# A change to a kernel

A Trainium2 kernel in raw Bass. Each change is traced through the code before it is run; then its result is given, and at the end why.

## The inputs

From the reference program:

~~~python
kernel_name = 'mk_flamingo_gated_d1_seqx_r4_20d72e'
~~~

The reference program's inputs, by name, type and shape:

~~~text
x: float32 [8, 512, 256]
ctx_1024: float32 [8, 64, 256]
mask_Bx1xSxS2_if1: int32 [8, 1, 512, 64]
g_xattn: float32 [1]
g_ffn: float32 [1]
L0_xattn_Wq: float32 [256, 256]
L0_xattn_bq: float32 [256]
L0_xattn_Wo: float32 [256, 256]
L0_xattn_bo: float32 [256]
L0_ffn_kernel: bfloat16 [256, 256]
L0_ffn_input_scale: float32 [1]
L0_ffn_kernel_scale: float32 [1]
L0_ffn_bias: bfloat16 [256]
~~~

## The kernel

This version passes the check below. Parts that the changes do not touch are left out, as marked.

~~~python
from contextlib import ExitStack
import numpy as np
import concourse.bass as bass
from concourse import mybir
ALU = mybir.AluOpType
ACT = mybir.ActivationFunctionType
AX_X = mybir.AxisListType.X
F32 = mybir.dt.float32
F32R = mybir.dt.float32r
BF16 = mybir.dt.bfloat16
FP8 = mybir.dt.float8e4
I32 = mybir.dt.int32
P = 128
MASKED = -(2.0 ** 100)
EPS = 1e-5
FP8_MAX = 240.0
def constants(D, H, KEYS):
# ... lines 18 to 20 left out
    ident = np.eye(P, dtype=np.float32)
    own_head = (row[:, None] // DK == np.arange(P // DK)[None, :]).astype(np.float32)
    own_half = ((np.arange(D)[None, :] // DK) % 2 == row[:, None] // KEYS).astype(np.float32)
    den = np.zeros((P, 2, 2, 2, 8), np.float32)
# ... lines 25 to 29 left out
    shift = np.zeros((P, pairs, 2, KEYS), np.float32)
# ... lines 31 to 37 left out
def build(nc, x, mask, mask_t, ctx_t, ctx_v, wq_t, bq_col, bq_row, wo_t, bo_row, gates, w_ffn, s_in, s_k, bias_row,
          const_f32, const_b16, out):
    B, S, D = x.shape
    KEYS = mask.shape[2]
    H = 16
    DK = D // H
    TILES = S // P
    HALVES = D // P
    HPH = P // DK
    GROUPS = 4
    SHIFT_ROWS = KEYS + 2 * H
# ... lines 49 to 53 left out
    assert (S, D, KEYS, DK, HALVES) == (512, 256, 64, 16, 2) and B % 2 == 0
    with ExitStack() as ctx:
        def sb(name, shape, dt=F32):
            return ctx.enter_context(nc.sbuf_tensor(name, shape, dt))
        def sem(name):
            return ctx.enter_context(nc.semaphore(name))
        cf = sb("cf", [P, P + HPH + D + 64 + 2])
        ident = cf[:, 0:P]
# ... lines 62 to 68 left out
        ones_b = cb[:, 9 * P:10 * P]
# ... lines 70 to 73 left out
        wo_hi = sb("wo_hi", [P, HALVES, D], F32R)
        wo_lo = sb("wo_lo", [P, HALVES, D], F32R)
# ... lines 76 to 90 left out
        ctxT = sb("ctxT", [P, HALVES, B * KEYS])
        kT = sb("kT", [P, HALVES, B * KEYS])
        kT_hi = sb("kT_hi", [P, HALVES, B * KEYS], F32R)
        kT_lo = sb("kT_lo", [P, HALVES, B * KEYS], F32R)
        k_stack = sb("k_stack", [STACK, HALVES, PAIRS_PER_HALF, B * KEYS], F32R)
        minus_half = sb("minus_half", [P, TILES])
        x_all = sb("x_all", [P, B, TILES, D])
        mask_i = [sb(f"mask_i{p}", [P, TILES, KEYS], I32) for p in range(2)]
        mask_ti = [sb(f"mask_ti{p}", [KEYS, S], I32) for p in range(2)]
        ctx2 = [sb(f"ctx2{p}", [P, HALVES, P]) for p in range(2)]
        stats = sb("stats", [P, TILES, 6])
        mv = sb("mv", [P, TILES, 2])
        vare = sb("vare", [P, TILES])
        rstd = sb("rstd", [P, TILES])
        z = sb("z", [P, TILES, D])
        z_hi = sb("z_hi", [P, HALVES, S], F32R)
        z_lo = sb("z_lo", [P, HALVES, S], F32R)
        flag = sb("flag", [P, S], BF16)
        qf = sb("qf", [P, HALVES, S])
# ... lines 110 to 112 left out
        k_hi = sb("k_hi", [P, HALVES, HPH, KEYS], F32R)
        k_pairs = [sb(f"k_pairs{p}", [STACK, HALVES * PAIRS_PER_HALF, 2, KEYS], F32R) for p in range(2)]
        v_blk = [sb(f"v_blk{p}", [P, D]) for p in range(2)]
        mbias = sb("mbias", [P, TILES, KEYS], BF16)
        shift = [sb(f"shift{p}", [SHIFT_ROWS, S], BF16) for p in range(2)]
        negmax = sb("negmax", [P, TILES, H])
        negmax_b = sb("negmax_b", [P, TILES, 2, H], BF16)
        probs = sb("probs", [P, 2 * GROUPS, S])
        pv = [sb(f"pv{p}", [P, HALVES, S]) for p in range(2)]
        den = sb("den", [P, S])
        rden = sb("rden", [P, TILES * H])
        rden_x = sb("rden_x", [P, TILES, HALVES, P])
        att = sb("att", [P, HALVES, S])
        att_hi = sb("att_hi", [P, HALVES, S], F32R)
        att_lo = sb("att_lo", [P, HALVES, S], F32R)
        wf_f, wf_c = (att[:, m].rearrange("p (k d) -> p k d", k=HALVES) for m in range(2))
        wf_e = pv[1][:, 0].rearrange("p (k d) -> p k d", k=HALVES)
        stats2 = sb("stats2", [P, TILES, 6])
        mv2 = sb("mv2", [P, TILES, 2])
        vare2 = sb("vare2", [P, TILES])
        rstd2 = sb("rstd2", [P, TILES])
        u = sb("u", [P, TILES, D], BF16)
        u8 = sb("u8", [P, HALVES, S], FP8)
        y = sb("y", [P, TILES, D], BF16)
        yb = sb("yb", [P, TILES, D], BF16)
        score = [ctx.enter_context(nc.psum_tensor(f"score{s}", [P, 2 * S], F32)) for s in range(2)]
        pv_ps = ctx.enter_context(nc.psum_tensor("pv_ps", [P, S], F32))
        den_ps = ctx.enter_context(nc.psum_tensor("den_ps", [P, S], F32))
        front_ps = ctx.enter_context(nc.psum_tensor("front_ps", [P, S], F32))
        rear_ps = ctx.enter_context(nc.psum_tensor("rear_ps", [P, S], F32))
# ... lines 143 to 148 stand in the diff
        c_loaded = sem("c_loaded")
        w_loaded = sem("w_loaded")
        x_loaded = [sem(f"x_loaded{b}") for b in range(2)]
        x_rest_loaded = sem("x_rest_loaded")
        m_loaded = [sem(f"m_loaded{p}") for p in range(2)]
# ... lines 154 to 170 left out
        stats_done = sem("stats_done")
        mv_done = sem("mv_done")
        vare_done = sem("vare_done")
        rstd_done = sem("rstd_done")
        z_ready = sem("z_ready")
# ... lines 176 to 179 left out
        mt_ready = sem("mt_ready")
        masked_counted = sem("masked_counted")
        flag_ready = sem("flag_ready")
# ... lines 183 to 195 left out
        shift_ready = sem("shift_ready")
# ... lines 197 to 200 left out
        den_copied = sem("den_copied")
        dent_done = sem("dent_done")
        rden_ready = sem("rden_ready")
        rdenx_ready = sem("rdenx_ready")
        rdent_done = sem("rdent_done")
        att_ready = sem("att_ready")
        atthi_ready = sem("atthi_ready")
        attlo_ready = sem("attlo_ready")
        wo_done = sem("wo_done")
        x1_ready = sem("x1_ready")
        stats2_done = sem("stats2_done")
        mv2_done = sem("mv2_done")
        vare2_done = sem("vare2_done")
        rstd2_done = sem("rstd2_done")
        u_ready = sem("u_ready")
        ut_done = sem("ut_done")
        u8_ready = sem("u8_ready")
        y_done = sem("y_done")
        y_ready = sem("y_ready")
        yb_ready = sem("yb_ready")
# ... lines 221 to 224 left out
        def wait(eng, s, n):
            if not (isinstance(n, int) and n <= 0):
                eng.wait_ge(s, n)
        def wait_all(eng, first, *rest):
            rest = [(s, n) for s, n in rest if not (isinstance(n, int) and n <= 0)]
            for _, n in rest:
                if not isinstance(n, int):
# ... lines 232 to 235 left out
        def all_iterations(eng, iteration):
            def plain(i):
                iteration(i, i % 2, ahead=i + 2 < B, front=0 <= i + 1 < B, current=0 <= i < B, rear=0 <= i - 1 < B,
# ... lines 239 to 241 left out
            with eng.Fori(0, (B - 4) // 2) as k:
                for h in range(2):
                    iteration(2 * k + (2 + h), h, ahead=True, front=True, current=True, rear=True, tail=True)
# ... lines 245 to 250 left out
        def _(sp):
# ... lines 252 to 267 left out
            def next_loads(b, k, p):
                wait_all(sp, (c_loaded, 16 * C_LOADS), (m_loaded[p], 48 * k), (mb_ready, b - 1), (mt_ready, b - 1),
                         (v_done, b - 1))
                batch_loads(bass.ds(b, 1), p)
            sp.dma_start(x_all[:, 0], x[0].rearrange("(t p) d -> p t d", p=P)).then_inc(x_loaded[0], 16)
# ... lines 273 to 282 left out
            sp.dma_start(x_all[:, 1], x[1].rearrange("(t p) d -> p t d", p=P)).then_inc(x_loaded[1], 16)
# ... lines 284 to 289 left out
            sp.dma_start(x_all[:, 2:B], x[2:B].rearrange("b (t p) d -> p b t d", p=P)).then_inc(x_rest_loaded, 16)
            def iteration(i, half, h, load):
                stack_q(i + 1)
                if load:
                    next_loads(i + 3, half + 1, h)
# ... lines 295 to 302 left out
            sp.dma_start(out[B - 2].rearrange("(t p) d -> p t d", p=P), x_all[:, B - 2]).then_inc(stored, 16)
            for h in range(2):
                sp.wait_ge(out_ready, 2 * B - 1 + h)
                sp.dma_start(out[B - 1, 2 * h * P:2 * (h + 1) * P].rearrange("(t p) d -> p t d", p=P),
                             x_all[:, B - 1, 2 * h:2 * h + 2]).then_inc(stored, 16)
            sp.wait_ge(stored, 16 * (B + 1))
        @block.gpsimd
        def _(pool):
            pool.memset(minus_half[:], -0.5)
# ... lines 312 to 314 left out
            def mask_bias(f, p):
                wait_all(pool, (half_ready, 1), (m_loaded[p], masks_of(f, p)),
                         (a_done, 4 * f))
                pool.tensor_scalar(mbias[:], mask_i[p][:], 0.0, MASKED, ALU.is_equal, ALU.mult).then_inc(mb_ready, 1)
            def mask_bias_by_key(e, p):
                wait_all(pool, (half_ready, 1), (m_loaded[p], masks_of(e, p)),
                         (b_done, 4 * e - 4))
                pool.tensor_scalar(shift[p][0:KEYS, :], mask_ti[p][:], 0.0, MASKED, ALU.is_equal,
                                   ALU.mult).then_inc(mt_ready, 1)
            def inverse_deviation(b, agg, first, result, first_done, result_done, agg_done, free):
                wait_all(pool, (half_ready, 1), (agg_done, b + 1),
                         (free, b))
                pool.tensor_scalar(first[:], agg[:, :, 1], EPS, None, ALU.add).then_inc(first_done, 1)
                wait(pool, first_done, b + 1)
                pool.tensor_tensor(result[:], first[:], minus_half[:], ALU.pow).then_inc(result_done, 1)
            def block_keys(f):
                if isinstance(f, int) and f == 0:
                    wait(pool, kt_ready, 2)
                wait(pool, a_done, 4 * f)
                shape = (P, HPH, KEYS)
                for m in range(HALVES):
                    ins = pool.tensor_tensor(k_hi[:, m],
                                             kT[:, m, bass.ds(f * KEYS, KEYS)].unsqueeze(1).broadcast_to(shape),
                                             own_head.unsqueeze(2).broadcast_to(shape), ALU.mult)
                ins.then_inc(khi_ready, 1)
            def q_low(f, m):
                wait(pool, qhi_ready, 2 * f + m + 1)
                wait(pool, q_staged, STAGED * f)
                pool.tensor_tensor(q_lo[:, m], qf[:, m], q_hi[:, m].bitcast(F32), ALU.subtract).then_inc(qlo_ready, 1)
            def att_low(r, m):
                wait(pool, atthi_ready, 2 * r + m + 1)
                pool.tensor_tensor(att_lo[:, m], att[:, m], att_hi[:, m].bitcast(F32), ALU.subtract).then_inc(attlo_ready, 1)
# ... lines 347 to 353 left out
                for n, part in enumerate((bo_part[0], bo_part[1], bo_rest)):
                    pool.tensor_copy(bo_rows[32 * n:32 * n + 1], part[32 * n:32 * n + 1]).then_inc(bo_ready, 1)
                    pool.wait_ge(bo_ready, n + 1)
            def iteration(i, pc, ahead, front, current, rear, tail):
                is_first = isinstance(i, int) and i == -2
# ... lines 359 to 364 stand in the diff
                    inverse_deviation(t, mv2, vare2, rstd2, vare2_done, rstd2_done, mv2_done, u_ready)
                if front:
                    block_keys(f)
# ... lines 368 to 377 stand in the diff
                if rear:
                    att_low(r, 0)
                    att_low(r, 1)
            all_iterations(pool, iteration)
# ... lines 382 to 392 stand in the diff
            nc.scalar.activation(wq_hi[:], wq[:], ACT.Copy).then_inc(wqhi_ready, 1)
            act.wait_ge(kt_ready, 2)
            nc.scalar.activation(kT_hi[:], kT[:], ACT.Copy).then_inc(kthi_ready, 1)
            def z_high(f, m):
                wait(act, zt_done, 2 * f + m + 1)
                wait(act, q_done, 2 * f)
                nc.scalar.activation(z_hi[:, m], front_ps[:, :], ACT.Copy).then_inc(zhi_ready, 1)
            def q_high(f, m):
# ... lines 401 to 403 left out
                nc.scalar.activation(q_hi[:, m], qf[:, m], ACT.Copy).then_inc(qhi_ready, 1)
# ... lines 405 to 409 left out
            def key_pairs(f, p):
                if isinstance(f, int) and f == 0:
                    act.wait_ge(k_staged, STAGED)
                wait(act, b_done, 4 * f - 4)
                for h in range(2):
                    ins = nc.scalar.activation(
                        k_pairs[p][:, :, h],
                        k_stack[:, :, :, bass.ds(f * KEYS, KEYS)].rearrange("p m j n -> p (m j) n").bitcast(F32),
                        ACT.Copy, scale=own_in_pair[:, h:h + 1])
                ins.then_inc(kpairs_ready, 1)
            def den_copy(c):
                wait(act, pv_done, 4 * c + 4)
                wait(act, dent_done, c)
                nc.scalar.activation(den[:], den_ps[:, :], ACT.Copy).then_inc(den_copied, 1)
            def spread_reciprocals(r):
                wait(act, rden_ready, r + 1)
                nc.scalar.activation(rden_x[:].rearrange("p t m (h e) -> p (t m h) e", e=DK),
                                     rden[:].unsqueeze(2).broadcast_to((P, TILES * H, DK)),
                                     ACT.Copy).then_inc(rdenx_ready, 1)
            def u_quantise(t):
                wait_all(act, (scales_ready, 1), (ut_done, t + 1))
                nc.scalar.activation(u8[:], rear_b.rearrange("p (m s) -> p m s", m=HALVES), ACT.Copy,
                                     scale=sc[:, 3:4], saturate=False).then_inc(u8_ready, 1)
            def shift_copy(f, p):
                wait(act, nmt_done, f + 1)
                wait(act, b_done, 4 * f - 4)
                nc.scalar.activation(shift[p][KEYS:SHIFT_ROWS, :], front_b[KEYS:SHIFT_ROWS, 0:S],
                                     ACT.Copy).then_inc(shift_ready, 1)
            def pv_copy(c, p, m):
                wait(act, pv_done, 4 * c + 2 * m + 2)
                wait(act, att_ready, 2 * c - 2)
                nc.scalar.activation(pv[p][:, m], pv_ps[:, :], ACT.Copy).then_inc(pv_copied, 1)
            def att_high(r, m):
                wait(act, att_ready, 2 * r + m + 1)
                nc.scalar.activation(att_hi[:, m], att[:, m], ACT.Copy).then_inc(atthi_ready, 1)
            def store(t):
                wait(act, out_ready, 2 * t + 2)
                act.dma_start(out[bass.ds(t, 1)].rearrange("a (n p) d -> p a n d", p=P),
                              x_all[:, bass.ds(t, 1)]).then_inc(stored, 16)
            def y_scale(t, h):
                wait(act, y_done, 2 * t + h + 1)
                nc.scalar.activation(y[:, 2 * h:2 * h + 2], rear_ps[:, :].rearrange("p (a d) -> p a d", a=2), ACT.Copy,
                                     scale=sc[:, 4:5]).then_inc(y_ready, 1)
            def iteration(i, pc, ahead, front, current, rear, tail):
                is_first = isinstance(i, int) and i == -2
# ... lines 455 to 460 stand in the diff
                    act.wait_ge(w_loaded, 16 * W_LOADS)
                    nc.scalar.activation(tgate[:], gate[:], ACT.Tanh).then_inc(tanh_ready, 1)
                    nc.scalar.activation(wo_hi[:], wo[:], ACT.Copy).then_inc(wohi_ready, 1)
                if front:
                    z_high(f, 0)
# ... lines 466 to 468 left out
                if front:
                    z_high(f, 1)
                if rear:
                    spread_reciprocals(r)
# ... lines 473 to 476 left out
                if front:
                    q_high(f, 0)
                if current:
                    pv_copy(c, pc, 0)
# ... lines 481 to 484 left out
                if front:
# ... lines 486 to 488 left out
                if front:
                    key_pairs(f, pf)
                if current:
                    pv_copy(c, pc, 1)
                    den_copy(c)
# ... lines 494 to 509 stand in the diff
                nc.scalar.activation(u8[:, :, 2 * h * P:2 * (h + 1) * P],
# ... lines 511 to 516 stand in the diff
        def _(dve):
            def split_projection():
                dve.wait_ge(wqhi_ready, 1)
                nc.vector.tensor_tensor(wq_lo[:], wq[:], wq_hi[:].bitcast(F32), ALU.subtract).then_inc(wqlo_ready, 1)
                for m in range(HALVES):
                    dve.wait_ge(kt_done, m + 1)
                    nc.vector.tensor_scalar(kT[:, m], score[0][:, m * S:(m + 1) * S], bq[:, m:m + 1], None,
                                            ALU.add).then_inc(kt_ready, 1)
# ... lines 525 to 527 left out
            def prepare_scales():
                dve.wait_ge(tanh_ready, 1)
                dve.wait_ge(wohi_ready, 1)
                nc.vector.tensor_tensor(wo_lo[:], wo[:], wo_hi[:].bitcast(F32), ALU.subtract).then_inc(wolo_ready, 1)
                nc.vector.reciprocal(sc[:, 0:2], scale_in[:]).then_inc(wf_step, 1)
                dve.wait_ge(wf_step, 1)
                nc.vector.tensor_scalar(sc[:, 5:6], sc[:, 0:1], sc[:, 0:1], None, ALU.mult).then_inc(wf_step, 1)
                nc.vector.tensor_scalar(sc[:, 8:9], scale_in[:, 0:1], scale_in[:, 1:2], None, ALU.mult)
# ... lines 536 to 538 left out
                nc.vector.tensor_scalar(sc[:, 6:7], sc[:, 2:3], -0.5, 1.0, ALU.mult, ALU.add)
                nc.vector.tensor_scalar(sc[:, 7:8], sc[:, 2:3], 1.0, None, ALU.add).then_inc(wf_step, 1)
                dve.wait_ge(wf_step, 4)
                nc.vector.tensor_scalar(sc[:, 3:4], sc[:, 0:1], sc[:, 6:7], None, ALU.mult)
                nc.vector.tensor_scalar(sc[:, 4:5], sc[:, 8:9], sc[:, 7:8], None, ALU.mult).then_inc(scales_ready, 1)
            def prepare_ffn():
                nc.vector.tensor_scalar(wf_f, wf[:], sc[:, 1:2], None, ALU.mult).then_inc(wf_step, 1)
                dve.wait_ge(wf_step, 5)
                nc.vector.tensor_scalar(wf_c, wf_f, FP8_MAX, -FP8_MAX, ALU.min, ALU.max)
                nc.vector.tensor_scalar(wf_8h[:], wf_f, 0.5, None, ALU.mult, saturate=False).then_inc(wf_step, 1)
                dve.wait_ge(wf_step, 6)
                nc.vector.tensor_copy(wf_8[:], wf_c, saturate=False)
                nc.vector.tensor_scalar(wf_f, wf_8h[:], 2.0, None, ALU.mult).then_inc(wf_step, 1)
# ... lines 552 to 554 left out
                nc.vector.scalar_tensor_tensor(wf_e.rearrange("p a b -> p (a b)"), wf_c.rearrange("p a b -> p (a b)"),
                                               -2.0, wf_f.rearrange("p a b -> p (a b)"), ALU.mult,
                                               ALU.add).then_inc(wf_step, 1)
                dve.wait_ge(wf_step, 9)
                nc.vector.tensor_tensor(wf_q[:], wf_8[:], wf_e, ALU.add).then_inc(wfq_ready, 1)
            def layer_norm_stats(b, st, agg, first_done, second_done):
                for n in range(TILES):
                    ins = nc.vector.bn_stats(st[:, n], x_all[:, bass.ds(b, 1), n].rearrange("p a d -> p (a d)"))
                ins.then_inc(first_done, 1)
                wait_all(dve, (x_loaded[0], 16), (first_done, b + 1))
                for n in range(TILES):
                    ins = nc.vector.bn_aggr(agg[:, n], st[:, n])
                ins.then_inc(second_done, 1)
            def first_stats(e):
                if isinstance(e, int) and e < 2:
# ... lines 570 to 572 left out
                layer_norm_stats(e, stats, mv, stats_done, mv_done)
            def first_norm(e):
                wait(dve, rstd_done, e + 1)
                wait(dve, zt_done, 2 * e)
                for n in range(TILES):
# ... lines 578 to 586 stand in the diff
                wait(dve, q_done, 2 * f)
                nc.vector.tensor_tensor(z_lo[:, m], front_ps[:, :], z_hi[:, m].bitcast(F32),
                                        ALU.subtract).then_inc(zlo_ready, 1)
            def q_float(f, m):
                wait(dve, q_done, 2 * f + m + 1)
                wait(dve, flag_ready, f + 1)
                wait(dve, qlo_ready, 2 * f)
                nc.vector.scalar_tensor_tensor(qf[:, m], front_ps[:, :], bq[:, m:m + 1], flag[:], ALU.add,
                                               ALU.mult).then_inc(qf_ready, 1)
            def block_values(f, p):
                wait(dve, v_done, f + 1)
                wait(dve, pv_done, 4 * f - 4)
                nc.vector.tensor_tensor(v_blk[p][:], front_ps[:, 0:D], own_half, ALU.mult).then_inc(vblk_ready, 1)
# ... lines 600 to 610 left out
            def reciprocals(r, ps):
                wait(dve, dent_done, r + 1)
                src = ps.rearrange("p (t a b m h e) -> p t a b m h e", t=TILES, a=2, b=2, m=2, h=2)
                dst = rden[:].rearrange("p (t m a b h) -> p t m a b h", t=TILES, m=2, a=2, b=2)
                for a in range(2):
                    for m in range(HALVES):
                        ins = nc.vector.reciprocal(dst[:, :, m, a], src[:, :, 1 - a, :, m, :, 0])
                ins.then_inc(rden_ready, 1)
            def attend(r, p, m, ps):
                wait(dve, rdent_done, 2 * r + m + 1)
                nc.vector.tensor_tensor(att[:, m], ps, pv[p][:, m], ALU.mult).then_inc(att_ready, 1)
            def residual(r, h, ps):
                wait(dve, wo_done, 2 * r + h + 1)
                xb = x_all[:, bass.ds(r, 1), 2 * h:2 * h + 2].rearrange("p a t d -> p (a t d)")
                nc.vector.scalar_tensor_tensor(xb, ps, tgate[:, 0:1], xb, ALU.mult,
                                               ALU.add).then_inc(x1_ready, 1)
            def second_norm(t):
                wait(dve, rstd2_done, t + 1)
                for n in range(TILES):
                    ins = nc.vector.tensor_scalar(u[:, n], x_all[:, bass.ds(t, 1), n].rearrange("p a d -> p (a d)"),
                                                  mv2[:, n, 0:1], rstd2[:, n:n + 1], ALU.subtract, ALU.mult)
                ins.then_inc(u_ready, 1)
            def add_bias(t, h):
                wait(dve, y_ready, 2 * t + h + 1)
                nc.vector.tensor_tensor(yb[:, 2 * h:2 * h + 2], y[:, 2 * h:2 * h + 2],
                                        bias_b[:].unsqueeze(1).broadcast_to((P, 2, D)), ALU.add).then_inc(yb_ready, 1)
            def output(t, h):
                wait(dve, yb_ready, 2 * t + h + 1)
                xb = x_all[:, bass.ds(t, 1), 2 * h:2 * h + 2].rearrange("p a t d -> p (a t d)")
                nc.vector.scalar_tensor_tensor(xb, yb[:, 2 * h:2 * h + 2].rearrange("p t d -> p (t d)"), tgate[:, 1:2],
                                               xb, ALU.mult, ALU.add).then_inc(out_ready, 1)
            def iteration(i, pc, ahead, front, current, rear, tail):
                is_first = isinstance(i, int) and i == -2
# ... lines 644 to 649 stand in the diff
                    first_stats(e)
                    dve.wait_ge(wq_loaded, 16)
# ... lines 652 to 660 stand in the diff
                    second_norm(t)
                if front:
                    z_low(f, 1)
                if is_second:
                    prepare_scales()
                if is_third:
                    prepare_ffn()
                if front:
                    q_float(f, 0)
                if later:
                    first_stats(e)
                if front:
                    q_float(f, 1)
                if later:
                    first_norm(e)
                if tail:
                    add_bias(t, 0)
                    output(t, 0)
                if front:
                    block_values(f, pf)
                if tail:
                    add_bias(t, 1)
                    output(t, 1)
                if rear:
                    attend(r, pf, 0, rear_ps[:, :])
                    attend(r, pf, 1, rear_ps[:, :])
# ... lines 687 to 738 stand in the diff
            pe.wait_ge(wq_loaded, 16)
            pe.wait_ge(ctx_loaded, 16)
            for m in range(HALVES):
                for k in range(HALVES):
# ... lines 743 to 761 stand in the diff
                for t in range(TILES):
                    ins = nc.tensor.transpose(front_ps[:, t * P:(t + 1) * P], z[:, t, m * P:(m + 1) * P], ident)
                ins.then_inc(zt_done, 1)
            def q_project(f, m):
                wait(pe, zlo_ready, 2 * f + 2)
                if m == 1:
                    wait(pe, qf_ready, 2 * f + 1)
                if isinstance(f, int) and f == 0 and m == 0:
                    pe.wait_ge(wqlo_ready, 1)
                steps = [(a, b, k) for k in range(HALVES) for a, b in ((wq_hi, z_hi), (wq_lo, z_hi), (wq_hi, z_lo))]
                for n, (a, b, k) in enumerate(steps):
                    ins = mm(front_ps[:, :], a[:, k, m * P:(m + 1) * P], b[:, k], start=(n == 0),
                             stop=(n == len(steps) - 1))
                ins.then_inc(q_done, 1)
            def v_project(f, p):
                wait(pe, qf_ready, 2 * f + 2)
                wait(pe, m_loaded[p], masks_of(f, p))
                if isinstance(f, int) and f == 0:
                    wait(pe, half_ready, 1)
                for k in range(HALVES):
                    mm(front_ps[:, 0:D], ctx2[p][:, k], wq[:, k], start=(k == 0), stop=False)
                ins = mm(front_ps[:, 0:D], ones_line[:], bq_line[:], start=False, stop=True)
                ins.then_inc(v_done, 1)
            def scores_by_query(f, p, t):
# ... lines 786 to 788 left out
                if t < 2:
                    wait(pe, exp_done, 4 * f - 1 + t)
                    if isinstance(f, int) and f == 0 and t == 0:
# ... lines 792 to 794 left out
                for m in range(HALVES):
                    dst = score[t % 2][:, m * S:(m + 1) * S]
                    mm(dst, q_hi[:, m, t * P:(t + 1) * P], k_hi[:, m].rearrange("p h j -> p (h j)"), start=True,
                       stop=False)
                    ins = mm(dst, ident_b, mbias[:, t].unsqueeze(1).broadcast_to((P, HPH, KEYS)), start=False, stop=True)
                ins.then_inc(a_done, 1)
            def negmax_transpose(f, ahead):
                wait(pe, nm_ready, f + 1)
                if ahead:
                    wait(pe, flag_ready, f + 2)
                else:
                    wait(pe, vblk_ready, f + 1)
                for t in range(TILES):
                    ins = nc.tensor.transpose(front_b[KEYS:SHIFT_ROWS, t * P:(t + 1) * P],
                                              negmax_b[:, t].rearrange("p a h -> p (a h)"), ident_b)
                ins.then_inc(nmt_done, 1)
            def scores_by_key(c, p, g):
                wait(pe, q_staged, STAGED * (c + 1))
                wait(pe, kpairs_ready, c + 1)
                wait(pe, shift_ready, c + 1)
# ... lines 815 to 818 left out
                for n in range(2):
# ... lines 820 to 822 left out
                    mm(dst, k_pairs[p][:, pair].rearrange("p h j -> p (h j)"), q_stack[:, m, j], start=True, stop=False)
                    ins = mm(dst, shift_w[0:SHIFT_ROWS, pair], shift[p][:], start=False, stop=True)
                ins.then_inc(b_done, 1)
            def weigh_values(c, p, g):
                wait(pe, exp_done, 4 * c + g + 1)
                wait(pe, vblk_ready, c + 1)
                if g == 0:
                    wait(pe, den_copied, c)
                if g % 2 == 0:
                    wait(pe, pv_copied, 2 * c + g // 2)
                for n in range(2):
                    pair = 2 * g + n
                    m, j = divmod(pair, 4)
                    mm(pv_ps[32 * j:32 * j + 32, :], v_blk[p][:, 32 * pair:32 * pair + 32], probs[:, pair], start=True,
                       stop=True)
                for n in range(2):
# ... lines 839 to 841 left out
                    ins = mm(den_ps[32 * jd:32 * jd + 32, :], den_w[:, m], probs[:, pair], start=(m == 0), stop=(m == 1))
                ins.then_inc(pv_done, 1)
            def den_transpose(r):
                wait(pe, den_copied, r + 1)
                wait(pe, x1_ready, 2 * r)
# ... lines 847 to 852 stand in the diff
                    wait(pe, y_ready, 2 * r)
                if m == 1:
                    wait(pe, att_ready, 2 * r + 1)
                for t in range(TILES):
                    ins = nc.tensor.transpose(rear_ps[:, t * P:(t + 1) * P], rden_x[:, t, m], ident)
                ins.then_inc(rdent_done, 1)
            def out_project(r, h, banks=None):
                wait(pe, attlo_ready, 2 * r + 2)
                if isinstance(r, int) and r == 0 and h == 0:
                    pe.wait_ge(wolo_ready, 1)
                    pe.wait_ge(bo_ready, 3)
                if h == 1 and not banks:
# ... lines 865 to 872 stand in the diff
                ins.then_inc(wo_done, 1)
            def u_transpose(r, rear):
                wait(pe, u_ready, r + 1)
                if rear:
                    wait(pe, rden_ready, r + 2)
                else:
                    wait(pe, x1_ready, 2 * r + 2)
                for m in range(HALVES):
                    for t in range(TILES):
                        ins = nc.tensor.transpose(rear_b[:, m * S + t * P:m * S + (t + 1) * P],
                                                  u[:, t, m * P:(m + 1) * P], ident_b)
                ins.then_inc(ut_done, 1)
            def ffn(r, h):
                if h == 0:
                    wait_all(pe, (wfq_ready, 1), (u8_ready, r + 1))
                else:
                    wait_all(pe, (wfq_ready, 1), (y_ready, 2 * r + 1))
                for t in (2 * h, 2 * h + 1):
                    for m in range(HALVES):
                        ins = mm(rear_ps[:, (t % 2) * D:(t % 2 + 1) * D], u8[:, m, t * P:(t + 1) * P], wf_q[:, m],
# ... lines 893 to 898 stand in the diff
                    z_transpose(f, 0)
                if current:
                    scores_by_key(c, pc, 0)
                if rear:
                    den_transpose(r)
                if current:
                    scores_by_key(c, pc, 1)
                if front:
                    z_transpose(f, 1)
                if current:
                    weigh_values(c, pc, 0)
                    scores_by_key(c, pc, 2)
                if tail:
                    u_transpose(t, rear)
                if front:
                    q_project(f, 0)
                if current:
                    weigh_values(c, pc, 1)
                if tail:
                    ffn(t, 0)
                if current:
                    scores_by_key(c, pc, 3)
                if front:
                    q_project(f, 1)
                if tail:
                    ffn(t, 1)
                if current:
                    weigh_values(c, pc, 2)
                if front:
                    v_project(f, pf)
                if rear:
                    rden_transpose(r, 0)
                if current:
                    weigh_values(c, pc, 3)
                if rear:
                    rden_transpose(r, 1)
# ... lines 935 to 971 stand in the diff
                pe.wait_ge(u_ready, B + h)
                for m in range(HALVES):
                    for t in (2 * h, 2 * h + 1):
                        ins = nc.tensor.transpose(last_u[h][:, m * S + t * P:m * S + (t + 1) * P],
                                                  u[:, t, m * P:(m + 1) * P], ident_b)
                ins.then_inc(ut_done, 1)
            for h in range(2):
                pe.wait_ge(u8_ready, B + h)
                pe.wait_ge(rden_ready, B)
                for t in (2 * h, 2 * h + 1):
                    for m in range(HALVES):
                        ins = mm(last_y[h][:, (t % 2) * D:(t % 2 + 1) * D], u8[:, m, t * P:(t + 1) * P], wf_q[:, m],
# ... lines 984 to 1027 left out
~~~

## The check

Each version is built for the chip and then run in the instruction-level simulator with its race detector on. The run must end, and the outputs must be finite and agree with the reference within bounds. A version can fail by a data race, a semaphore race, a deadlock, NaN or inf, wrong values, a read of memory that it has not written, or a refusal by the build. The simulator fills memory that was never written with NaN and refuses most reads of bytes that still belong to an earlier tile.

## Change 1, to the kernel above

~~~diff
--- before.py
+++ after.py
@@ -143,6 +143,7 @@
         front_b = front_ps[:, :].bitcast(BF16)
         rear_b = rear_ps[:, :].bitcast(BF16)
         last_den, last_rden, last_wo = front_ps[:, :], (score[0][:, 0:S], score[0][:, S:2 * S]), (score[1][:, 0:S], score[1][:, S:2 * S])
+        last_att, last_att_hi, last_att_lo = qf, z_hi, z_lo
         last_u, last_y = (pv_ps[:, :].bitcast(BF16), rear_b), (den_ps[:, :], front_ps[:, :])
         wq_loaded = sem("wq_loaded")
         ctx_loaded = sem("ctx_loaded")
@@ -359,6 +360,8 @@
                 is_second = isinstance(i, int) and i == -1
                 is_third = isinstance(i, int) and i == 0
                 later = ahead and not (isinstance(i, int) and i == -2)
+                is_last = isinstance(i, int) and i == B - 1
+                inner_rear = rear and not is_last
                 f, r, e, t = i + 1, i - 1, i + 2, i - 2
                 pf = 1 - pc
                 if tail:
@@ -368,10 +371,13 @@
                     mask_bias(f, pf)
                 if is_second:
                     split_bo()
-                if ahead:
+                if is_first:
                     inverse_deviation(e, mv, vare, rstd, vare_done, rstd_done, mv_done, z_ready)
                 if front:
                     q_low(f, 0)
+                if later:
+                    inverse_deviation(e, mv, vare, rstd, vare_done, rstd_done, mv_done, z_ready)
+                if front:
                     q_low(f, 1)
                 if ahead:
                     mask_bias_by_key(e, pc)
@@ -382,11 +388,10 @@
             inverse_deviation(B - 2, mv2, vare2, rstd2, vare2_done, rstd2_done, mv2_done, u_ready)
             for h in range(2):
                 half = slice(2 * h, 2 * h + 2)
-                pool.wait_ge(mv2_done, B + h)
-                pool.wait_ge(u_ready, B - 1)
-                pool.tensor_scalar(vare2[:, half], mv2[:, half, 1], EPS, None, ALU.add).then_inc(vare2_done, 1)
-                pool.wait_ge(vare2_done, B + h)
-                pool.tensor_tensor(rstd2[:, half], vare2[:, half], minus_half[:, half], ALU.pow).then_inc(rstd2_done, 1)
+                pool.wait_ge(mv_done, B + h + 1)
+                pool.tensor_scalar(vare[:, half], mv[:, half, 1], EPS, None, ALU.add).then_inc(vare_done, 1)
+                pool.wait_ge(vare_done, B + h + 1)
+                pool.tensor_tensor(rstd[:, half], vare[:, half], minus_half[:, half], ALU.pow).then_inc(rstd_done, 1)
         @block.scalar
         def _(act):
             act.wait_ge(wq_loaded, 16)
@@ -455,6 +460,8 @@
                 is_second = isinstance(i, int) and i == -1
                 is_third = isinstance(i, int) and i == 0
                 later = ahead and not (isinstance(i, int) and i == -2)
+                is_last = isinstance(i, int) and i == B - 1
+                inner_rear = rear and not is_last
                 c, f, r, t = i, i + 1, i - 1, i - 2
                 pf = 1 - pc
                 if is_second:
@@ -494,16 +501,18 @@
                 if rear:
                     att_high(r, 0)
                     att_high(r, 1)
+                if is_last:
+                    spread_reciprocals(B - 1)
                 if front:
                     shift_copy(f, pf)
                 if tail:
                     store(t)
             all_iterations(act, iteration)
-            spread_reciprocals(B - 1)
+            for m in range(HALVES):
+                act.wait_ge(att_ready, 2 * B - 1 + m)
+                nc.scalar.activation(last_att_hi[:, m], last_att[:, m], ACT.Copy).then_inc(atthi_ready, 1)
             u_quantise(B - 2)
-            att_high(B - 1, 0)
             y_scale(B - 2, 0)
-            att_high(B - 1, 1)
             y_scale(B - 2, 1)
             for h in range(2):
                 act.wait_ge(ut_done, B + h)
@@ -511,6 +520,7 @@
                                      last_u[h].rearrange("p (m s) -> p m s", m=HALVES)[:, :, 2 * h * P:2 * (h + 1) * P],
                                      ACT.Copy, scale=sc[:, 3:4], saturate=False).then_inc(u8_ready, 1)
                 act.wait_ge(y_done, 2 * B - 1 + h)
+                act.wait_ge(yb_ready, 2 * B - 2)
                 nc.scalar.activation(y[:, 2 * h:2 * h + 2], last_y[h].rearrange("p (a d) -> p a d", a=2), ACT.Copy,
                                      scale=sc[:, 4:5]).then_inc(y_ready, 1)
         @block.vector
@@ -578,9 +588,9 @@
                     ins = nc.vector.tensor_scalar(z[:, n], x_all[:, bass.ds(e, 1), n].rearrange("p a d -> p (a d)"),
                                                   mv[:, n, 0:1], rstd[:, n:n + 1], ALU.subtract, ALU.mult)
                 ins.then_inc(z_ready, 1)
-            def unmasked_flag(e):
+            def unmasked_flag(e, bank):
                 wait(dve, masked_counted, e + 1)
-                nc.vector.tensor_scalar(flag[:], front_ps[:, :], KEYS * MASKED, None,
+                nc.vector.tensor_scalar(flag[:], bank, KEYS * MASKED, None,
                                         ALU.not_equal).then_inc(flag_ready, 1)
             def z_low(f, m):
                 wait(dve, zhi_ready, 2 * f + m + 1)
@@ -644,6 +654,8 @@
                 is_second = isinstance(i, int) and i == -1
                 is_third = isinstance(i, int) and i == 0
                 later = ahead and not (isinstance(i, int) and i == -2)
+                is_last = isinstance(i, int) and i == B - 1
+                inner_rear = rear and not is_last
                 f, r, e, t = i + 1, i - 1, i + 2, i - 2
                 pf = 1 - pc
                 if is_first:
@@ -652,9 +664,11 @@
                     first_norm(e)
                     dve.wait_ge(c_loaded, 16 * C_LOADS)
                     split_projection()
+                if front:
+                    z_low(f, 0)
+                if is_second:
                     split_keys()
-                if front:
-                    z_low(f, 0)
+                    unmasked_flag(f, den_ps[:, :])
                 if rear:
                     reciprocals(r, rear_ps[:, :])
                 if tail:
@@ -687,52 +701,55 @@
                 if front:
                     row_max(f, 0)
                     row_max(f, 1)
-                if ahead:
-                    unmasked_flag(e)
+                if later:
+                    unmasked_flag(e, front_ps[:, :])
                 if front:
                     row_max(f, 2)
+                if is_last:
+                    reciprocals(B - 1, last_den)
                 if rear:
                     residual(r, 0, rear_ps[:, :])
                 if front:
                     row_max(f, 3)
                     split_max(f)
-                if rear:
+                if inner_rear:
                     residual(r, 1, rear_ps[:, :])
                     wait_all(dve, (x_loaded[0], 16), (x1_ready, 2 * r + 2))
                     layer_norm_stats(r, stats2, mv2, stats2_done, mv2_done)
             all_iterations(dve, iteration)
             r = B - 1
-            reciprocals(r, last_den)
-            second_norm(B - 2)
             for m in range(HALVES):
-                attend(r, r % 2, m, last_rden[m])
+                dve.wait_ge(rdent_done, 2 * r + m + 1)
+                nc.vector.tensor_tensor(last_att[:, m], last_rden[m], pv[r % 2][:, m], ALU.mult).then_inc(att_ready, 1)
+            residual(r - 1, 1, rear_ps[:, :])
+            dve.wait_ge(x1_ready, 2 * r)
+            layer_norm_stats(r - 1, stats2, mv2, stats2_done, mv2_done)
             for m in range(HALVES):
                 dve.wait_ge(atthi_ready, 2 * r + m + 1)
-                nc.vector.tensor_tensor(att_lo[:, m], att[:, m], att_hi[:, m].bitcast(F32),
+                nc.vector.tensor_tensor(last_att_lo[:, m], last_att[:, m], last_att_hi[:, m].bitcast(F32),
                                         ALU.subtract).then_inc(attlo_ready, 1)
-            add_bias(B - 2, 0)
-            add_bias(B - 2, 1)
-            output(B - 2, 0)
-            output(B - 2, 1)
+            second_norm(r - 1)
             for h in range(2):
                 residual(r, h, last_wo[h])
                 dve.wait_ge(x1_ready, 2 * r + h + 1)
                 for n in (2 * h, 2 * h + 1):
-                    ins = nc.vector.bn_stats(stats2[:, n], x_all[:, r, n])
-                ins.then_inc(stats2_done, 1)
-                dve.wait_ge(stats2_done, B + h)
+                    ins = nc.vector.bn_stats(stats[:, n], x_all[:, r, n])
+                ins.then_inc(stats_done, 1)
+                dve.wait_ge(stats_done, B + h + 1)
                 for n in (2 * h, 2 * h + 1):
-                    ins = nc.vector.bn_aggr(mv2[:, n], stats2[:, n])
-                ins.then_inc(mv2_done, 1)
+                    ins = nc.vector.bn_aggr(mv[:, n], stats[:, n])
+                ins.then_inc(mv_done, 1)
             for h in range(2):
-                dve.wait_ge(rstd2_done, B + h)
+                dve.wait_ge(rstd_done, B + h + 1)
+                dve.wait_ge(ut_done, r)
                 for n in (2 * h, 2 * h + 1):
-                    ins = nc.vector.tensor_scalar(u[:, n], x_all[:, r, n], mv2[:, n, 0:1], rstd2[:, n:n + 1],
+                    ins = nc.vector.tensor_scalar(u[:, n], x_all[:, r, n], mv[:, n, 0:1], rstd[:, n:n + 1],
                                                   ALU.subtract, ALU.mult)
                 ins.then_inc(u_ready, 1)
-            for h in range(2):
-                add_bias(r, h)
-                output(r, h)
+            for b in (r - 1, r):
+                for h in range(2):
+                    add_bias(b, h)
+                    output(b, h)
         @block.tensor
         def _(pe):
             mm = nc.tensor.matmul
@@ -743,19 +760,17 @@
                     ins = mm(score[0][:, m * S:(m + 1) * S], wq[:, k, m * P:(m + 1) * P], ctxT[:, k], start=(k == 0),
                              stop=(k == HALVES - 1))
                 ins.then_inc(kt_done, 1)
-            def count_masked(e, p):
+            def count_masked(e, p, bank):
+                wait(pe, mt_ready, e + 1)
                 if isinstance(e, int) and e == 0:
                     pe.wait_ge(c_loaded, 16 * C_LOADS)
-                wait(pe, mt_ready, e + 1)
                 wait(pe, vblk_ready, e)
-                mm(front_ps[:, :], ones_b[0:KEYS], shift[p][0:KEYS], start=True, stop=True).then_inc(masked_counted, 1)
+                mm(bank, ones_b[0:KEYS], shift[p][0:KEYS], start=True, stop=True).then_inc(masked_counted, 1)
             def z_transpose(f, m):
                 wait(pe, z_ready, f + 1)
                 if isinstance(f, int) and f == 0 and m == 0:
                     pe.wait_ge(c_loaded, 16 * C_LOADS)
-                if m == 0 and isinstance(f, int) and f == 0:
-                    wait(pe, flag_ready, 1)
-                elif m == 0:
+                if m == 0:
                     wait(pe, shift_ready, f)
                 else:
                     wait(pe, zlo_ready, 2 * f + 1)
@@ -847,6 +862,12 @@
                 for t in range(TILES):
                     ins = nc.tensor.transpose(rear_ps[:, t * P:(t + 1) * P], den[:, t * P:(t + 1) * P], ident)
                 ins.then_inc(dent_done, 1)
+            def last_den_transpose():
+                pe.wait_ge(den_copied, B)
+                pe.wait_ge(shift_ready, B)
+                for t in range(TILES):
+                    ins = nc.tensor.transpose(last_den[:, t * P:(t + 1) * P], den[:, t * P:(t + 1) * P], ident)
+                ins.then_inc(dent_done, 1)
             def rden_transpose(r, m):
                 wait(pe, rdenx_ready, r + 1)
                 if m == 0:
@@ -865,8 +886,8 @@
                     wait(pe, x1_ready, 2 * r + 1)
                 for t in (2 * h, 2 * h + 1):
                     dst = (banks[h] if banks else rear_ps[:, :])[:, (t % 2) * D:(t % 2 + 1) * D]
-                    steps = [(a, w, m) for m in range(HALVES)
-                             for a, w in ((att_hi, wo_hi), (att_lo, wo_hi), (att_hi, wo_lo))]
+                    hi, lo = (last_att_hi, last_att_lo) if banks else (att_hi, att_lo)
+                    steps = [(a, w, m) for m in range(HALVES) for a, w in ((hi, wo_hi), (lo, wo_hi), (hi, wo_lo))]
                     for n, (a, w, m) in enumerate(steps):
                         mm(dst, a[:, m, t * P:(t + 1) * P], w[:, m], start=(n == 0), stop=False)
                     ins = mm(dst, ones_b[0:BO_ROWS], bo_rows[:], start=False, stop=True)
@@ -893,6 +914,12 @@
                                  start=(m == 0), stop=(m == HALVES - 1))
                 ins.then_inc(y_done, 1)
             def iteration(i, pc, ahead, front, current, rear, tail):
+                is_first = isinstance(i, int) and i == -2
+                is_second = isinstance(i, int) and i == -1
+                is_third = isinstance(i, int) and i == 0
+                later = ahead and not (isinstance(i, int) and i == -2)
+                is_last = isinstance(i, int) and i == B - 1
+                inner_rear = rear and not is_last
                 c, f, r, e, t = i, i + 1, i - 1, i + 2, i - 2
                 pf = 1 - pc
                 if front:
@@ -935,37 +962,37 @@
                 if front:
                     scores_by_query(f, pf, 0)
                     scores_by_query(f, pf, 1)
-                if ahead:
-                    count_masked(e, pc)
+                if is_first:
+                    count_masked(e, pc, den_ps[:, :])
+                if later:
+                    count_masked(e, pc, front_ps[:, :])
                 if front:
                     scores_by_query(f, pf, 2)
+                if is_last:
+                    last_den_transpose()
                 if rear:
                     out_project(r, 0)
                 if front:
                     scores_by_query(f, pf, 3)
-                if rear:
+                if inner_rear:
                     out_project(r, 1)
                 if front:
                     negmax_transpose(f, ahead)
             all_iterations(pe, iteration)
             r = B - 1
-            pe.wait_ge(den_copied, B)
-            pe.wait_ge(shift_ready, B)
-            for t in range(TILES):
-                ins = nc.tensor.transpose(last_den[:, t * P:(t + 1) * P], den[:, t * P:(t + 1) * P], ident)
-            ins.then_inc(dent_done, 1)
-            u_transpose(B - 2, False)
             pe.wait_ge(rdenx_ready, B)
             pe.wait_ge(exp_done, 4 * B - 1)
             for m in range(HALVES):
                 for t in range(TILES):
                     ins = nc.tensor.transpose(last_rden[m][:, t * P:(t + 1) * P], rden_x[:, t, m], ident)
                 ins.then_inc(rdent_done, 1)
-            ffn(B - 2, 0)
+            out_project(r - 1, 1)
             pe.wait_ge(exp_done, 4 * B)
             out_project(r, 0, last_wo)
-            ffn(B - 2, 1)
             out_project(r, 1, last_wo)
+            u_transpose(r - 1, False)
+            ffn(r - 1, 0)
+            ffn(r - 1, 1)
             pe.wait_ge(pv_copied, 2 * B)
             pe.wait_ge(y_ready, 2 * B - 2)
             for h in range(2):
~~~

### Trace

1. Hunks in order.
   - Aliases: `last_att, last_att_hi, last_att_lo = qf, z_hi, z_lo`.
   - Pool loop: `inverse_deviation(e, mv…)` moves between `q_low(f, 0)` and `q_low(f, 1)`, except at i=-2.
   - Pool tail: uses vare, rstd, mv with counts B+h+1.
   - ACT: `spread_reciprocals(B - 1)` moves into i=B-1. The last att_hi goes to z_hi, and there is a new wait `yb_ready, 2 * B - 2`.
   - DVE: `unmasked_flag` takes a bank, with den_ps used for batch 0 at i=-1. `split_keys` follows `z_low(0, 0)`. `reciprocals(B-1)` is inside i=B-1. `residual(B-2, 1)` and its statistics move to the tail, and the last statistics go to stats/mv.
   - PE: `count_masked` takes a bank. The flag wait of `z_transpose(0, 0)` is gone. `last_den_transpose` moves into i=B-1, and `out_project(B-2, 1)`, `u_transpose` and `ffn` are reordered in the tail.

2. Can the Pool move form a cycle? At a middle trip (i=4, f=5, e=6), Pool runs `q_low(5,0)` after qhi_ready 11, which ACT gives after `q_float(5,0)`. It then waits for mv_done 7 and z_ready 6. DVE reaches `first_stats(6)` directly after `q_float(5,0)`, and z_ready 6 came from the previous trip. `q_float(5,1)` needs qlo_ready 10, from trip 3. `first_norm(6)` waits for rstd_done 7, which Pool supplies without `q_low(5,1)`. No cycle. At i=-2 the old order holds; at i=-1 `later` is true and e=1.

3. Batch 0's flag. At i=-2 PE waits for mt_ready 1 and c_loaded, then writes den_ps and sets masked_counted to 1. At i=-1 DVE waits for 1 and writes flag, flag_ready 1. Could `weigh_values(0)` overwrite den_ps before that read? It waits for `vblk_ready, c + 1` = 1, and `block_values(0)` follows the flag on DVE. Closed. The e=1 count goes to front_ps after vblk_ready 1, and `negmax_transpose(0)` needs flag_ready 2, so that bank is protected too. `z_transpose(0,0)` is now the first writer of front_ps, so its removed wait guarded nothing that remains.

4. `split_keys` now follows `z_low(0,0)`. That needs zhi_ready 1. ACT gives it at i=-1 after kthi_ready and, by the printed lines, after `act.wait_ge(w_loaded, …)`. Would any of these depend on split_keys? wqhi, kT_hi, tanh and wo_hi do not. The consumer is k staging, whose SP lines are left out; `key_pairs(0)` waits for k_staged much later than z_high on ACT. If SP issued the weights behind the k staging, a cycle would exist, but no printed line shows that. The point remains open as a small risk.

5. PE at i=B-1. `last_den_transpose` waits for den_copied B and shift_ready B. ACT `den_copy(B-1)` needs pv_done 4B, already issued by PE, and dent_done B-1 from `den_transpose(B-2)`. front_ps was last read by block_values (before negmax_transpose through vblk_ready B) and by shift_copy (shift_ready B). The bank is free.

6. DVE at i=B-1 runs attend(B-2) twice, then `reciprocals(B-1)` (dent_done B), then `residual(B-2,0)`. Does ACT still read rden? attend waited for rdent_done, which follows rdenx_ready B-1, so that read is over. ACT runs att_high(B-2), then spread(B-1) after rden_ready B. The PE reads of rden_x ended with rdent_done 2B-2, which attend saw before reciprocals. Nor is PE blocked in `out_project(B-2,0)`: attlo 2B-2 needs only the att_high calls ahead of the spread.

7. Tail start. PE waits for rdenx_ready B and exp_done 4B-1, and transposes into the two banks of score[0]; exp group 3 is on score[1]. Are both halves of pv written when DVE reads them? rdenx_ready B comes from an ACT instruction behind `pv_copy(B-1,1)` in a strict FIFO queue, and DVE waits for rdent_done. Yes.

8. The aliases. Does anyone still need qf when DVE writes last_att? Readers are q_high on ACT and q_low on Pool. PE's `scores_by_key(B-1)` waited for q_staged STAGED*B, and staging is what protects q_lo (`wait(pool, q_staged, STAGED * f)`); its SP wait is left out. PE's rdent_done then reaches DVE. ACT's q_high(B-1) precedes rdenx_ready B. For z_hi and z_lo, the readers are q_project(B-1) and z_low; `q_float(B-1,1)` waited for q_done 2B on DVE, and ACT waits for att_ready 2B-1 from DVE. Both are float32r tensors of the same shape as att_hi, so the operands remain legal.

9. Does the new alias protect att_hi/att_lo of B-2? `out_project(B-2,1)` selects them because banks is None. It waits for x1_ready 2B-3, from `residual(B-2,0)` in i=B-1. `residual(r - 1, 1)` waits for wo_done 2B-2. DVE reaches it after its last_att writes, whose rdent_done increments precede this projection on PE. The order agrees.

10. attlo_ready has two producers. Could DVE's increments satisfy PE's wait for 2B-2? They follow `residual(B-2,1)`, which waited for wo_done 2B-2, hence for PE past that wait. The increments are ordered.

11. Statistics. stats2_done and mv2_done reach B-1; Pool waits for mv2_done B-1 and u_ready B-2. second_norm(B-2) gets rstd2_done B-1. u was read by u_transpose(B-3), earlier on PE than the wo_done that DVE saw. For batch B-1, first_stats left stats_done and mv_done at B, and Pool's inverse_deviation left vare_done and rstd_done at B. The tail gives B+1 and B+2, matching `B + h + 1`. mv is free of Pool's read, because first_norm(B-1) waited for rstd_done B, and of first_norm's own reads, because z_ready B comes back to DVE through PE's z_transpose(B-1) and ACT as zhi_ready. rstd is rewritten after mv_done B+1, behind first_norm on DVE.

12. Remaining PE tail. out_project(B-1) needs exp_done 4B and attlo 2B, and writes four D-wide pieces over two score[1] banks. Then u_transpose(B-2) needs u_ready B-1 and x1_ready 2B-2; rear_ps has been read. ACT quantises at ut_done B-1, u8_ready B-1. ffn gives y_done 2B-3, y_scale gives y_ready 2B-3, then the second half gives 2B-2. ACT reaches this after both last att_hi copies, which need only att_ready.

13. Last batch. u is rewritten after `dve.wait_ge(ut_done, r)` = B-1. PE transposes both halves at u_ready B and B+1, after y_ready 2B-2 and pv_copied 2B, into pv_ps and rear_b. Both u writes precede add_bias(B-2) on DVE, so ACT's wait for yb_ready 2B-2 can be met: DVE needs only y_ready 2B-3 and 2B-2 there. That same wait protects y from overwriting. u8 is rewritten after y_scale saw y_done 2B-2, so ffn(B-2) is done reading it. last_y uses den_ps (den_copied B) and front_ps (rden_ready B). Counts for y_ready are 2B-1 and 2B, as add_bias expects.

14. Stores: ACT issues B-2 and SP three, matching B+1. out_ready still rises in batch order, since the final loop outputs B-2 before B-1.

15. Weighing: every printed count and every reused buffer has a closing wait. The riskiest new access is the DVE write of last_att over qf, closed by PE's `q_staged, STAGED * (c + 1)` wait plus rdent_done. The startup position of split_keys against hidden SP lines keeps some doubt about a deadlock. The forecast is that the check will pass.

Verdict before the run: it passes the check (chance of passing: 82 in 100).

### Result

The version passed the check.

## Why change 1 passed

A near version failed with a data race:

~~~text
RaceCondition: Single-core race (core 0)
WRITE(y) without proper synchronization with prior op READ(y) which is DVE instruction #400, but this WRITE is only synchronized with DVE instructions through #399.
Prior Instruction I-1752 : DVE TensorTensor wait:S[y_ready]>=13 out=[dt.bfloat16@yb_set:[[1024, 128], [1, 512]]] in=[dt.bfloat16@y_set:[[1024, 128], [1, 512]], dt.bfloat16@bias_b_set:[[256, 128], [0, 2], [1, 256]]] op=AluOpType.add  update:S[yb_ready]++1
[cut]
~~~

From that version to this one:

~~~diff
--- before.py
+++ after.py
@@ -521,4 +521,5 @@
                                      ACT.Copy, scale=sc[:, 3:4], saturate=False).then_inc(u8_ready, 1)
                 act.wait_ge(y_done, 2 * B - 1 + h)
+                act.wait_ge(yb_ready, 2 * B - 2)
                 nc.scalar.activation(y[:, 2 * h:2 * h + 2], last_y[h].rearrange("p (a d) -> p a d", a=2), ACT.Copy,
                                      scale=sc[:, 4:5]).then_inc(y_ready, 1)
~~~

The weak place is `y` in the tail. The change puts both batches' `add_bias` at the end of the DVE stream, in `for b in (r - 1, r)`. ACT meanwhile writes `y` for batch B-2 through `y_scale`, and then writes the same buffer for batch B-1. The waits that write already had, `ut_done` and `y_done`, follow from DVE's `u_ready`, which precedes every tail `add_bias`. They say nothing about whether DVE has read batch B-2's `y`.

`act.wait_ge(yb_ready, 2 * B - 2)` closes this: the count is reached only when both `add_bias(B - 2, h)` have finished reading. It can be met, since those need only `y_ready` 2B-3 and 2B-2.

The near version lacks just that line. Its message names a write of `y` unordered with a DVE TensorTensor that waits for `y_ready` 13 and increments `yb_ready`. That is `add_bias` with 2t+h+1 = 13, so t=6, h=0; as batch B-2 this means B=8, which agrees with `x: float32 [8, 512, 256]`.

The rule, that a write must be ordered after an earlier read by another engine, comes from the message; a skill page adds that engines synchronise only through semaphores. In the kernel before the change, `add_bias(B - 2, …)` stood ahead of the last `residual` and `u` writes on DVE, so `u_ready` B, through PE and ACT, covered the read.

On a chip. No chip run of this version is shown, and a pass in the simulator leaves that open.

The trace in hindsight. The forecast was right. Step 13 decided it: it names the wait for `yb_ready` 2B-2, shows it can be met, and says it "protects y from overwriting", which the near version confirms. Step 15 ranks the `last_att` write over `qf` as riskiest; the near run shows `y` was a place where one missing line fails.



Step 4's doubt about SP order and step 8's staging wait rested on left-out lines; the pass settles both for the simulator.

To carry over. When a tail is reordered so that a reader of a single buffer moves later on its engine, check that the next writer on another engine still waits for that reader's own increment or for something that follows from it, because the old order may have come only through other semaphores.
